# Peeling of the software-pipeline driver's first trips, and the first-use waits on DMA completion semaphores, in all dense and edge phases

A Trainium2 kernel in raw Bass, reviewed for correctness before it was run.

## The reference

~~~python
import numpy as np
import jax
import jax.numpy as jnp
def _softmax(x, axis=-1):
    return jax.nn.softmax(x, axis=axis)
def _gelu(x):
    return jax.nn.gelu(x, approximate=True)
def _silu(x):
    return jax.nn.silu(x)
def _sigmoid(x):
    return jax.nn.sigmoid(x)
def _layernorm(x, axis=-1, eps=1e-05):
    m = jnp.mean(x, axis=axis, keepdims=True)
    v = jnp.var(x, axis=axis, keepdims=True)
    return (x - m) / jnp.sqrt(v + eps)
def _scatter_add(tgt, idx, src, axis=0):
    return tgt.at[idx].add(src)
def _segment_sum(src, seg, n):
    return jax.ops.segment_sum(src, seg, n)
kernel_name = 'mk_gnn_preln_d4_gnn_r32_c33542'
def setup_inputs(seed: int=0):
    np.random.seed(seed)
    _w = jnp.asarray
    def _rec_inputs():
        import jax
        import jax.numpy as jnp
        _gk = jax.random.key(seed)
        x = -0.000202 + 1 * jax.random.normal(jax.random.fold_in(_gk, 1), (50000, 128), jnp.float32)
        src = jax.random.randint(jax.random.fold_in(_gk, 2), (25000,), 0, 50000, jnp.int32)
        dst = jnp.minimum((50000 * jax.random.uniform(jax.random.fold_in(_gk, 3), (25000,)) ** 2.0).astype(jnp.int32), 49999)
        _o = jnp.argsort(dst, stable=True)
        src = src[_o]
        dst = dst[_o]
        edge_attr_128 = -8.513e-05 + 0.999844 * jax.random.normal(jax.random.fold_in(_gk, 12), (25000, 128), jnp.float32)
        edge_weight = jax.random.uniform(jax.random.fold_in(_gk, 14), (25000,), jnp.float32, 0.0, 0.999999)
        return (x, src, dst, edge_attr_128, edge_weight)
    x, src, dst, edge_attr_128, edge_weight = _rec_inputs()
    def _L0_gnn_setup():
        import jax, jax.numpy as jnp
        import numpy as np
        N = 50000
        E = 18750
        IN_CH = 128
        HEADS = 8
        HEAD_DIM = 16
        OUT_CH = 128
        NEG_SLOPE = 0.2
        LN_EPS = 1e-05
        key = jax.random.key(seed)
        ks = jax.random.split(key, 9)
        x = jax.random.normal(ks[0], (N, IN_CH), dtype=jnp.float32)
        edge_index = jax.random.randint(ks[1], (2, E), 0, N, dtype=jnp.int64)
        lin_w = jax.random.normal(ks[2], (HEADS * HEAD_DIM, IN_CH), dtype=jnp.float32) * 0.05
        att_src = jax.random.normal(ks[3], (1, HEADS, HEAD_DIM), dtype=jnp.float32) * 0.1
        att_dst = jax.random.normal(ks[4], (1, HEADS, HEAD_DIM), dtype=jnp.float32) * 0.1
        gat_bias = jnp.zeros((HEADS * HEAD_DIM,), dtype=jnp.float32)
        proj_w = jax.random.normal(ks[5], (OUT_CH, HEADS * HEAD_DIM), dtype=jnp.float32) * 0.05
        proj_b = jnp.zeros((OUT_CH,), dtype=jnp.float32)
        ln_gamma = jnp.ones((OUT_CH,), dtype=jnp.float32)
        ln_beta = jnp.zeros((OUT_CH,), dtype=jnp.float32)
        return {'x': x, 'edge_index': edge_index, 'lin_w': lin_w, 'att_src': att_src, 'att_dst': att_dst, 'gat_bias': gat_bias, 'proj_w': proj_w, 'proj_b': proj_b, 'ln_gamma': ln_gamma, 'ln_beta': ln_beta}
    _L0_gnn_all = _L0_gnn_setup()
    _L0_gnn_in = {k: v for k, v in _L0_gnn_all.items() if k in ('lin_w', 'att_src', 'att_dst', 'gat_bias', 'proj_w', 'proj_b', 'ln_gamma', 'ln_beta')}
    del _L0_gnn_all
    def _L1_gnn_setup():
        import jax, jax.numpy as jnp
        import numpy as np
        N, E, D, G, H, O = (10000, 20000, 128, 128, 512, 128)
        def mish(x):
            return x * jnp.tanh(jax.nn.softplus(x))
        key = jax.random.key(seed)
        ks = jax.random.split(key, 10)
        nodes = jax.random.normal(ks[0], (N, D), dtype=jnp.float32)
        edges = jax.random.normal(ks[1], (E, D), dtype=jnp.float32)
        globals_g = jax.random.normal(ks[2], (1, G), dtype=jnp.float32)
        senders = jax.random.randint(ks[3], (E,), 0, N)
        receivers = jax.random.randint(ks[4], (E,), 0, N)
        lim_e = np.sqrt(6.0 / (D + D)).astype(np.float32)
        W_e_k = jax.random.uniform(ks[5], (D, D), jnp.float32, -lim_e, lim_e)
        W_e_b = jnp.zeros((D,), jnp.float32)
        eps = jnp.zeros((1, 1), jnp.float32)
        lim1 = np.sqrt(6.0 / (D + G + H)).astype(np.float32)
        W1 = jax.random.uniform(ks[6], (D + G, H), jnp.float32, -lim1, lim1)
        b1 = jnp.zeros((H,), jnp.float32)
        lim2 = np.sqrt(6.0 / (H + O)).astype(np.float32)
        W2 = jax.random.uniform(ks[7], (H, O), jnp.float32, -lim2, lim2)
        b2 = jnp.zeros((O,), jnp.float32)
        return {'nodes': nodes, 'edges': edges, 'globals_g': globals_g, 'W_e_k': W_e_k, 'W_e_b': W_e_b, 'eps': eps, 'W1': W1, 'b1': b1, 'W2': W2, 'b2': b2, 'senders': senders, 'receivers': receivers}
    _L1_gnn_all = _L1_gnn_setup()
    _L1_gnn_in = {k: v for k, v in _L1_gnn_all.items() if k in ('globals_g', 'W_e_k', 'W_e_b', 'eps', 'W1', 'b1', 'W2', 'b2')}
    del _L1_gnn_all
    def _L2_gnn_setup():
        import jax, jax.numpy as jnp
        import numpy as np
        N_VAR, N_FAC, N_EDGE, D = (3125, 50000, 31250, 128)
        key = jax.random.key(seed)
        ks = jax.random.split(key, 8)
        return {'variables': jax.random.normal(ks[0], (N_VAR, D), dtype=jnp.float32), 'factors': jax.random.normal(ks[1], (N_FAC, D), dtype=jnp.float32), 'senders': jax.random.randint(ks[2], (N_EDGE,), 0, N_VAR), 'receivers': jax.random.randint(ks[3], (N_EDGE,), 0, N_FAC), 'Wm': jax.random.normal(ks[4], (2 * D, D), dtype=jnp.float32) * (1.0 / np.sqrt(2 * D)), 'bm': jnp.zeros((D,), dtype=jnp.float32), 'Wc': jax.random.normal(ks[5], (2 * D, D), dtype=jnp.float32) * (1.0 / np.sqrt(2 * D)), 'bc': jnp.zeros((D,), dtype=jnp.float32)}
    _L2_gnn_all = _L2_gnn_setup()
    _L2_gnn_in = {k: v for k, v in _L2_gnn_all.items() if k in ('factors', 'Wm', 'bm', 'Wc', 'bc')}
    del _L2_gnn_all
    def _L3_gnn_setup():
        import jax, jax.numpy as jnp
        import numpy as np
        N = 3125
        E = 50000
        D_IN = 128
        D_OUT = 128
        LN_EPS = 1e-05
        key = jax.random.key(seed)
        ks = jax.random.split(key, 5)
        features = jax.random.normal(ks[0], (N, D_IN), dtype=jnp.float32)
        adj_indices = jax.random.randint(ks[1], (2, E), 0, N, dtype=jnp.int64)
        adj_values = jax.random.uniform(ks[2], (E,), dtype=jnp.float32)
        weight = jax.random.normal(ks[3], (D_IN, D_OUT), dtype=jnp.float32) * (1.0 / np.sqrt(D_IN))
        bias = jax.random.normal(ks[4], (1, D_OUT), dtype=jnp.float32) * 0.1
        ln_gamma = jnp.ones((D_OUT,), dtype=jnp.float32)
        ln_beta = jnp.zeros((D_OUT,), dtype=jnp.float32)
        return {'features': features, 'adj_indices': adj_indices, 'adj_values': adj_values, 'weight': weight, 'bias': bias, 'ln_gamma': ln_gamma, 'ln_beta': ln_beta}
    _L3_gnn_all = _L3_gnn_setup()
    _L3_gnn_in = {k: v for k, v in _L3_gnn_all.items() if k in ('weight', 'bias', 'ln_gamma', 'ln_beta')}
    del _L3_gnn_all
    return {'x': x, 'src': src, 'dst': dst, 'edge_attr_128': edge_attr_128, 'edge_weight': edge_weight, 'L0_gnn_lin_w': _L0_gnn_in['lin_w'], 'L0_gnn_att_src': _L0_gnn_in['att_src'], 'L0_gnn_att_dst': _L0_gnn_in['att_dst'], 'L0_gnn_gat_bias': _L0_gnn_in['gat_bias'], 'L0_gnn_proj_w': _L0_gnn_in['proj_w'], 'L0_gnn_proj_b': _L0_gnn_in['proj_b'], 'L0_gnn_ln_gamma': _L0_gnn_in['ln_gamma'], 'L0_gnn_ln_beta': _L0_gnn_in['ln_beta'], 'L1_gnn_globals_g': _L1_gnn_in['globals_g'], 'L1_gnn_W_e_k': _L1_gnn_in['W_e_k'], 'L1_gnn_W_e_b': _L1_gnn_in['W_e_b'], 'L1_gnn_eps': _L1_gnn_in['eps'], 'L1_gnn_W1': _L1_gnn_in['W1'], 'L1_gnn_b1': _L1_gnn_in['b1'], 'L1_gnn_W2': _L1_gnn_in['W2'], 'L1_gnn_b2': _L1_gnn_in['b2'], 'L2_gnn_factors': _L2_gnn_in['factors'], 'L2_gnn_Wm': _L2_gnn_in['Wm'], 'L2_gnn_bm': _L2_gnn_in['bm'], 'L2_gnn_Wc': _L2_gnn_in['Wc'], 'L2_gnn_bc': _L2_gnn_in['bc'], 'L3_gnn_weight': _L3_gnn_in['weight'], 'L3_gnn_bias': _L3_gnn_in['bias'], 'L3_gnn_ln_gamma': _L3_gnn_in['ln_gamma'], 'L3_gnn_ln_beta': _L3_gnn_in['ln_beta']}
def reference(x, src, dst, edge_attr_128, edge_weight, L0_gnn_lin_w, L0_gnn_att_src, L0_gnn_att_dst, L0_gnn_gat_bias, L0_gnn_proj_w, L0_gnn_proj_b, L0_gnn_ln_gamma, L0_gnn_ln_beta, L1_gnn_globals_g, L1_gnn_W_e_k, L1_gnn_W_e_b, L1_gnn_eps, L1_gnn_W1, L1_gnn_b1, L1_gnn_W2, L1_gnn_b2, L2_gnn_factors, L2_gnn_Wm, L2_gnn_bm, L2_gnn_Wc, L2_gnn_bc, L3_gnn_weight, L3_gnn_bias, L3_gnn_ln_gamma, L3_gnn_ln_beta):
    import jax
    import jax.numpy as jnp
    def _L0_gnn_ref(x, edge_index, lin_w, att_src, att_dst, gat_bias, proj_w, proj_b, ln_gamma, ln_beta):
        import jax, jax.numpy as jnp
        import numpy as np
        N = 50000
        E = 18750
        IN_CH = 128
        HEADS = 8
        HEAD_DIM = 16
        OUT_CH = 128
        NEG_SLOPE = 0.2
        LN_EPS = 1e-05
        n = x.shape[0]
        h = (x @ lin_w.T).reshape(n, HEADS, HEAD_DIM)
        a_src = (h * att_src).sum(-1)
        a_dst = (h * att_dst).sum(-1)
        loops = jnp.arange(n, dtype=edge_index.dtype)
        src = jnp.concatenate([edge_index[0], loops])
        dst = jnp.concatenate([edge_index[1], loops])
        logits = jax.nn.leaky_relu(a_src[src] + a_dst[dst], NEG_SLOPE)
        seg_max = jax.ops.segment_max(logits, dst, num_segments=n)
        e = jnp.exp(logits - seg_max[dst])
        denom = jax.ops.segment_sum(e, dst, num_segments=n)
        alpha = e / denom[dst]
        agg = jax.ops.segment_sum(h[src] * alpha[:, :, None], dst, num_segments=n)
        gat_out = agg.reshape(n, HEADS * HEAD_DIM) + gat_bias
        out = gat_out @ proj_w.T + proj_b
        mu = out.mean(-1, keepdims=True)
        var = ((out - mu) ** 2).mean(-1, keepdims=True)
        out = (out - mu) * jax.lax.rsqrt(var + LN_EPS) * ln_gamma + ln_beta
        return out
    def _L1_gnn_ref(nodes, edges, globals_g, W_e_k, W_e_b, eps, W1, b1, W2, b2, senders, receivers):
        import jax, jax.numpy as jnp
        import numpy as np
        N, E, D, G, H, O = (10000, 20000, 128, 128, 512, 128)
        def mish(x):
            return x * jnp.tanh(jax.nn.softplus(x))
        n = nodes.shape[0]
        sent = nodes[senders]
        e = mish(sent + edges @ W_e_k + W_e_b)
        agg = jax.ops.segment_sum(e, receivers, num_segments=n)
        h = (1.0 + eps) * nodes + agg
        g = jnp.broadcast_to(globals_g, (n, globals_g.shape[-1]))
        h = jnp.concatenate([h, g], axis=-1)
        h = jax.nn.relu(h @ W1 + b1) @ W2 + b2
        return h
    def _L2_gnn_ref(variables, factors, senders, receivers, Wm, bm, Wc, bc):
        import jax, jax.numpy as jnp
        import numpy as np
        N_VAR, N_FAC, N_EDGE, D = (3125, 50000, 31250, 128)
        x_i = variables[senders]
        x_j = factors[receivers]
        x = jnp.concatenate([x_i, x_j], axis=-1)
        msg = jax.nn.relu(x @ Wm + bm)
        agg = jax.ops.segment_sum(msg, senders, num_segments=variables.shape[0])
        h = jnp.concatenate([variables, agg], axis=-1)
        h = jax.nn.relu(h @ Wc + bc)
        return variables + h
    def _L3_gnn_ref(features, adj_indices, adj_values, weight, bias, ln_gamma, ln_beta):
        import jax, jax.numpy as jnp
        import numpy as np
        N = 3125
        E = 50000
        D_IN = 128
        D_OUT = 128
        LN_EPS = 1e-05
        h = features @ weight
        row, col = (adj_indices[0], adj_indices[1])
        msg = adj_values[:, None] * h[col]
        agg = jax.ops.segment_sum(msg, row, num_segments=features.shape[0])
        x = jax.nn.elu(agg + bias)
        mu = jnp.mean(x, axis=-1, keepdims=True)
        var = jnp.mean(jnp.square(x - mu), axis=-1, keepdims=True)
        return (x - mu) * jax.lax.rsqrt(var + LN_EPS) * ln_gamma + ln_beta
    edge_index = jnp.stack([src, dst])
    h = jnp.maximum(_layernorm(x, axis=-1), 0.0)
    x = x + _L0_gnn_ref(h, edge_index, L0_gnn_lin_w, L0_gnn_att_src, L0_gnn_att_dst, L0_gnn_gat_bias, L0_gnn_proj_w, L0_gnn_proj_b, L0_gnn_ln_gamma, L0_gnn_ln_beta)
    h = jnp.maximum(_layernorm(x, axis=-1), 0.0)
    x = x + _L1_gnn_ref(h, edge_attr_128, L1_gnn_globals_g, L1_gnn_W_e_k, L1_gnn_W_e_b, L1_gnn_eps, L1_gnn_W1, L1_gnn_b1, L1_gnn_W2, L1_gnn_b2, src, dst)
    h = jnp.maximum(_layernorm(x, axis=-1), 0.0)
    x = x + _L2_gnn_ref(h, L2_gnn_factors, src, dst, L2_gnn_Wm, L2_gnn_bm, L2_gnn_Wc, L2_gnn_bc)
    h = jnp.maximum(_layernorm(x, axis=-1), 0.0)
    x = x + _L3_gnn_ref(h, edge_index, edge_weight, L3_gnn_weight, L3_gnn_bias, L3_gnn_ln_gamma, L3_gnn_ln_beta)
    return x
_drawn_inputs = setup_inputs
def setup_inputs(seed=0):
    import zlib
    import numpy as np
    out = dict(_drawn_inputs(seed))
    spreads = {'L0_gnn_gat_bias': (0.0, 0.1),
     'L0_gnn_proj_b': (0.0, 0.1),
     'L0_gnn_ln_gamma': (1.0, 0.2),
     'L0_gnn_ln_beta': (0.0, 0.1),
     'L1_gnn_W_e_b': (0.0, 0.384),
     'L1_gnn_b1': (0.0, 0.1),
     'L1_gnn_b2': (0.0, 0.1),
     'L2_gnn_bm': (0.0, 0.8),
     'L2_gnn_bc': (0.0, 0.321),
     'L3_gnn_ln_gamma': (1.0, 0.2),
     'L3_gnn_ln_beta': (0.0, 0.1)}
    factors = {'L0_gnn_att_src': 3.886, 'L0_gnn_att_dst': 8.0}
    for name, (base, spread) in spreads.items():
        noise = np.random.default_rng([zlib.crc32(name.encode()), seed]).standard_normal(out[name].shape)
        drawn = base * np.exp(spread * noise) if base else spread * noise
        out[name] = jnp.asarray(drawn.astype(out[name].dtype))
    for name, factor in factors.items():
        out[name] = (out[name] * factor).astype(out[name].dtype)
    return out
~~~

## The kernel before

This version passed the check below.

Parts that the change does not touch are left out, as marked.

~~~python
import concourse.bass as bass
from concourse import mybir
from contextlib import ExitStack
F32, I32, BF16 = mybir.dt.float32, mybir.dt.int32, mybir.dt.bfloat16
ALU = mybir.AluOpType
ACT = mybir.ActivationFunctionType
P = 128
D = 128
N, E = 50000, 25000
HEADS, HD = 8, 16
HID = 512
SLOTS = 4
BLK = P * SLOTS
NBLK = 98
NPAD = NBLK * BLK
TILES = 196
EPAD = TILES * P
GROUPS = 50
SROWS = (GROUPS + 2) * BLK + 16
PAD_ROWS = SROWS - EPAD
AW = D + 2 * HEADS
XW = D + 2
LO = 256
LN_EPS = 1e-5
SKIP = 1.0e6
LOWEST = -3.0e38
class Tally:
    def __init__(self, eng, sem, per):
        self.eng, self.sem, self.per = eng, sem, per
    def begin(self, turn):
        self.base, self.n = turn * self.per, 0
    def inc(self, instruction):
        self.n += 1
        instruction.then_inc(self.sem, 1)
    def wait(self):
        self.eng.wait_ge(self.sem, self.base + self.n)
    def end(self):
        assert self.n == self.per, f"per must be {self.n}"
def tables(nc):
    def dram(name, rows, cols):
        return nc.dram_tensor(name, (rows, cols), F32).ap()
# ... lines 42 to 59 left out
def prepare(nc, a, w):
    with ExitStack() as c:
        loaded, folded, vec, step = (c.enter_context(nc.semaphore(n)) for n in
                                     ("w_loaded", "w_folded", "w_vec", "w_step"))
        ps = c.enter_context(nc.psum_tensor("w_ps", [P, 4, 512], F32))
        att = c.enter_context(nc.sbuf_tensor("w_att", [P, 2], F32))
        attm = c.enter_context(nc.sbuf_tensor("w_attm", [P, 2 * HEADS], F32))
        linw = c.enter_context(nc.sbuf_tensor("w_linw", [P, D], F32))
        gatb = c.enter_context(nc.sbuf_tensor("w_gatb", [P, D], F32))
        projb = c.enter_context(nc.sbuf_tensor("w_projb", [P, D], F32))
        w1b = c.enter_context(nc.sbuf_tensor("w_w1b", [P, HID], F32))
        glob = c.enter_context(nc.sbuf_tensor("w_glob", [P, 1], F32))
        b1 = c.enter_context(nc.sbuf_tensor("w_b1", [P, 4], F32))
        block = new_block(nc, c, [loaded, folded, vec, step])
        loads = [(w["ident"][:, :], a["ident"]), (w["hmask"][:, :], a["hmask"]), (w["expand"][:, :], a["expand"]),
                 (w["wl"][:, 0:D], a["linwT"]), (w["proj"][:, :], a["projT"]), (linw[:, :], a["linw"]),
# ... lines 76 to 88 left out
        def _(dve):
            nc.vector.memset(w["eps"][:, :], LN_EPS)
            dve.wait_ge(loaded, 16 * len(loads))
            for k in range(2):
                nc.vector.tensor_scalar(attm[:, k * HEADS:(k + 1) * HEADS], w["hmask"][:, :], att[:, k:k + 1], None,
                                        ALU.mult).then_inc(vec, 1)
            nc.vector.tensor_scalar(w["eps1"][:, :], w["eps1"][:, :], 1.0, None, ALU.add).then_inc(step, 1)
            dve.wait_ge(folded, 1)
            nc.vector.tensor_copy(w["wl"][:, D:AW], ps[:, 0, 0:2 * HEADS])
            nc.vector.tensor_tensor(w["c0"][:, :], ps[:, 1, 0:D], projb[:, :], ALU.add)
            nc.vector.tensor_tensor(w["b1"][:, :], ps[:, 2, 0:4], b1[:, :], ALU.add).then_inc(step, 1)
            dve.wait_ge(step, 2)
        @block.tensor
        def _(pe):
# ... lines 103 to 109 left out
def sort_edges(nc, a, w, t, which):
    col, row = a[which + "_col"], a[which + "_row"]
    out = t["by_dst" if which == "dst" else "by_src"]
    STEPS = TILES // SLOTS
    with ExitStack() as c:
        def sb(name, shape, dt=F32):
            return c.enter_context(nc.sbuf_tensor(f"s{which}_{name}", shape, dt))
        sems = []
        def sem(name):
            sems.append(c.enter_context(nc.semaphore(f"s{which}_{name}")))
# ... lines 120 to 126 left out
        incl, start = sb("incl", [P, 2, LO]), sb("start", [P, 2, LO])
        count = sb("count", [P, 2, 2, LO])
        rowsum, scr = sb("rowsum", [P, 2]), sb("scr", [P, 2, SLOTS, LO], BF16)
        occ, prev, pos, posi = sb("occ", [P, SLOTS]), sb("prev", [P, TILES]), sb("pos", [P, TILES]), sb("posi", [P, TILES], I32)
# ... lines 131 to 133 left out
        cnt_ps = c.enter_context(nc.psum_tensor(f"s{which}_cnt", [P, 2, LO], F32))
        look_ps = c.enter_context(nc.psum_tensor(f"s{which}_look", [P, 2, 512], F32))
        base_ps = c.enter_context(nc.psum_tensor(f"s{which}_base", [P, 512], F32))
        loaded, vec, hots, counted, seeded, base_ok = (sem(n) for n in ("loaded", "vec", "hots", "counted", "seeded", "base"))
        rows_in, rows_free, hot_t, updated, copied, looked, picked = (sem(n) for n in
            ("rows_in", "rows_free", "hot_t", "updated", "copied", "looked", "picked"))
        p4_ready, gate, posrdy = (sem(n) for n in ("p4_ready", "gate", "posrdy"))
        sent = w["dma"][0:2]
        sems += sent
# ... lines 143 to 245 left out
        def _(act):
            with act.Fori(0, TILES, 2) as i:
                for u in range(2):
                    act.wait_ge(updated, SLOTS + i + u)
                    act.wait_ge(seeded, 1)
                    act.wait_ge(looked, SLOTS + i + u - 1)
                    nc.scalar.activation(count[:, u, :, :], cnt_ps[:, :, :], ACT.Copy).then_inc(copied, 1)
        @block.tensor
        def _(pe):
# ... lines 255 to 269 left out
            pe.wait_ge(vec, 4)
            nc.tensor.matmul(base_ps[:, 0:2], tri[:, 1, :], rowsum[:, :], start=True, stop=True)
            nc.tensor.matmul(base_ps[:, 1:2], tri[:, 2, :], rowsum[:, 0:1], start=False, stop=True,
                             skip_group_check=True).then_inc(base_ok, 1)
            pe.wait_ge(vec, 6)
            nc.tensor.matmul(cnt_ps[:, :, :], w["ident"][:, :], start[:, :, :], start=True, stop=True).then_inc(seeded, 1)
            with pe.Fori(0, STEPS) as i:
                pe.wait_ge(hot_t, i + 1)
                for j in range(SLOTS):
                    pe.wait_ge(copied, i * SLOTS + j + 1)
                    pe.wait_ge(picked, i * SLOTS + j + 1)
                    for k in range(2):
                        last = nc.tensor.matmul(look_ps[:, j % 2, 0:LO], oh_t[:, k, j * P:(j + 1) * P],
                                                count[:, j % 2, k, :], start=(k == 0), stop=(k == 1))
                    last.then_inc(looked, 1)
                    pe.wait_ge(hots, TILES + i * SLOTS + j + 1)
                    count_tile(j).then_inc(updated, 1)
AHEAD = 4
def done(eng, sem, g, before=0):
    eng.wait_ge(sem, g + (AHEAD + 1 - before))
def pipelined(eng, stages, count, unroll):
    longest = max(lag for _, lag in stages)
    turns = (count - longest) // unroll
    def step(tau, i):
        for stage, lag in stages:
            at = tau - lag
            if i is None:
                if 0 <= at < count:
                    stage(at, at // unroll, at % unroll)
            else:
                stage(i * unroll + at, i + at // unroll, at % unroll)
    for tau in range(longest):
        step(tau, None)
    with eng.Fori(0, turns) as i:
        for u in range(unroll):
            step(longest + u, i)
    for tau in range(longest + turns * unroll, count + longest):
        step(tau, None)
class Phase:
    def __init__(self, nc, ctx, name):
        self.nc, self.ctx, self.name, self.steps, self.all = nc, ctx, name, [], []
        self.gate = self.sem("gate")
    def sb(self, name, shape, dt=F32):
        return self.ctx.enter_context(self.nc.sbuf_tensor(f"{self.name}_{name}", shape, dt))
    def ps(self, name, shape):
        return self.ctx.enter_context(self.nc.psum_tensor(f"{self.name}_{name}", shape, F32))
    def sem(self, name):
        self.all.append(self.ctx.enter_context(self.nc.semaphore(f"{self.name}_{name}")))
        return self.all[-1]
    def dma(self, w, n):
        first = sum(s in w["dma"] for s in self.all)
        self.all += w["dma"][first:first + n]
        return w["dma"][first:first + n]
    def sems(self, name, n):
        return [self.sem(f"{name}{k}") for k in range(n)]
    def step(self, *names):
        made = [self.sem(n) for n in names]
        self.steps += made
        return made
    def apart(self, eng):
        eng.sem_inc(self.gate, 1)
    def start(self, eng):
        for s in self.steps:
            eng.sem_inc(s, AHEAD)
def transposes4(nc, out, src, ident):
    for j in range(SLOTS):
        last = nc.tensor.transpose(out[:, j * P:(j + 1) * P], src[:, j, 0:D], ident[:, :])
    return last
def stats4(ph, tally, src, st, mv):
# ... lines 339 to 342 left out
    tally.wait()
    ph.apart(tally.eng)
    for j in range(SLOTS):
        last = nc.vector.bn_aggr(mv[:, j, :], st[:, j, :])
# ... lines 347 to 351 left out
def attention_inputs(nc, a, w, t):
    with ExitStack() as c:
# ... lines 354 to 357 left out
        psT, psO = ph.ps("psT", [P, 2, BLK]), ph.ps("psO", [P, 2, SLOTS, LO])
        loaded, stored = ph.sems("loaded", 2), ph.dma(w, 2)
        s_stat, s_sd, s_rs, s_h, s_tr, s_hT, s_mm, s_o = ph.step("stat", "sd", "rs", "h", "tr", "hT", "mm", "o")
        ch1, ch2 = ph.sems("ch", 2)
        block = new_block(nc, c, ph.all)
# ... lines 363 to 370 left out
        def _(pool):
            def store(g, q, b):
                done(pool, s_o, g)
                pool.dma_start(blocks4(t["att"], g * BLK), o[:, b]).then_inc(stored[b], 16)
                pool.dma_start(blocks4(t["gat"], g * BLK), o[:, b, :, 0:D]).then_inc(stored[b], 16)
            pipelined(pool, [(store, 0)], NBLK, 2)
            for b in range(2):
                pool.wait_ge(stored[b], 16 * NBLK)
        @block.vector
        def _(dve):
            c1, c2 = Tally(dve, ch1, 1), Tally(dve, ch2, 1)
            def stats(g, q, b):
                dve.wait_ge(loaded[b], q * 16 + 16)
                done(dve, s_rs, g, 2)
                done(dve, s_sd, g, 2)
                c1.begin(g)
                stats4(ph, c1, x[:, b], st[:, b], mv[:, b]).then_inc(s_stat, 1)
                c1.end()
            def scale(g, q, b):
                done(dve, s_sd, g)
                done(dve, s_h, g, 2)
                c2.begin(g)
                c2.inc(nc.vector.reciprocal(rs[:, b, :], sd[:, b, :]))
                c2.wait()
                nc.vector.scalar_tensor_tensor(nm[:, b, :], mv[:, b, :, 0], -1.0, rs[:, b, :], ALU.mult, ALU.mult).then_inc(s_rs, 1)
                c2.end()
            def evacuate(g, q, b):
                done(dve, s_mm, g)
                dve.wait_ge(stored[b], q * 32)
                nc.vector.tensor_copy(o[:, b], psO[:, b, :, 0:AW]).then_inc(s_o, 1)
            pipelined(dve, [(scale, 1), (stats, 0), (evacuate, 2)], NBLK, 2)
        @block.scalar
        def _(act):
            def deviation(g, q, b):
                done(act, s_stat, g)
                done(act, s_rs, g, 2)
                nc.scalar.activation(sd[:, b, :], mv[:, b, :, 1], ACT.Sqrt, bias=w["eps"][:, :]).then_inc(s_sd, 1)
            def relu(g, q, b):
                done(act, s_rs, g)
                done(act, s_tr, g, 2)
                normalise4(nc, h[:, b], x[:, b], lambda j: rs[:, b, j:j + 1], lambda j: nm[:, b, j:j + 1], ACT.Relu).then_inc(s_h, 1)
            def evacuate(g, q, b):
                done(act, s_tr, g)
                done(act, s_mm, g, 2)
                nc.scalar.activation(hT[:, b], psT[:, b], ACT.Copy).then_inc(s_hT, 1)
            pipelined(act, [(deviation, 0), (relu, 1), (evacuate, 2)], NBLK, 2)
        @block.tensor
        def _(pe):
            def turn(g, q, b):
# ... lines 420 to 429 left out
def attention_outputs(nc, a, w, t):
    with ExitStack() as c:
# ... lines 432 to 436 left out
        psT, psO = ph.ps("psT", [P, 2, BLK]), ph.ps("psO", [P, 2, BLK])
        loaded, stored = ph.sems("loaded", 2), ph.dma(w, 2)
        s_xb, s_tr, s_gT, s_mm, s_st1, s_sd1, s_rs1, s_y, s_st2, s_sd2, s_xo = ph.step(
            "xb", "tr", "gT", "mm", "st1", "sd1", "rs1", "y", "st2", "sd2", "xo")
        ch1, ch2, ch3, ch4 = ph.sems("ch", 4)
# ... lines 442 to 452 left out
        def _(pool):
# ... lines 454 to 457 left out
            def store(g, q, b):
                done(pool, s_xo, g)
                pool.dma_start(blocks4(t["x1"], g * BLK), xo[:, b]).then_inc(stored[b], 16)
            pipelined(pool, [(shift, 0), (store, 2)], NBLK, 2)
            for b in range(2):
                pool.wait_ge(stored[b], 16 * (NBLK // 2))
        @block.vector
        def _(dve):
            c1, c2, c3, c4 = Tally(dve, ch1, 2), Tally(dve, ch2, 1), Tally(dve, ch3, 3), Tally(dve, ch4, 1)
            def first(g, q, b):
                done(dve, s_mm, g)
                done(dve, s_y, g, 2)
                done(dve, s_rs1, g, 2)
                c1.begin(g)
                c1.inc(nc.vector.tensor_tensor(o[:, b], psO[:, b].rearrange("p (j d) -> p j d", j=SLOTS),
                                        w["c0"][:, :].unsqueeze(1).to_broadcast([P, SLOTS, D]), ALU.add))
                c1.wait()
                stats4(ph, c1, o[:, b], st[:, 0, b], mv[:, 0, b]).then_inc(s_st1, 1)
                c1.end()
            def scale(g, q, b):
                done(dve, s_sd1, g)
                c2.begin(g)
                c2.inc(nc.vector.reciprocal(rs[:, b, :], sd[:, 0, b, :]))
                c2.wait()
                nc.vector.scalar_tensor_tensor(nm[:, b, :], mv[:, 0, b, :, 0], -1.0, rs[:, b, :], ALU.mult, ALU.mult).then_inc(s_rs1, 1)
                c2.end()
            def second(g, q, b):
                done(dve, s_y, g)
                done(dve, s_xb, g)
                dve.wait_ge(stored[b], q * 16)
                c3.begin(g)
                c3.inc(nc.vector.tensor_tensor(y[:, b], y[:, b], w["g0"][:, :].unsqueeze(1).to_broadcast([P, SLOTS, D]), ALU.mult))
                c3.wait()
                c3.inc(nc.vector.tensor_tensor(xo[:, b, :, 0:D], y[:, b], xb[:, b], ALU.add))
                c3.wait()
                stats4(ph, c3, xo[:, b], st[:, 1, b], mv[:, 1, b]).then_inc(s_st2, 1)
                c3.end()
            def finish(g, q, b):
                done(dve, s_sd2, g)
                c4.begin(g)
                c4.inc(nc.vector.reciprocal(xo[:, b, :, D:D + 1], sd[:, 1, b, :].unsqueeze(2)))
                c4.wait()
                nc.vector.scalar_tensor_tensor(xo[:, b, :, D + 1:XW], mv[:, 1, b, :, 0:1], -1.0, xo[:, b, :, D:D + 1], ALU.mult, ALU.mult).then_inc(s_xo, 1)
                c4.end()
            pipelined(dve, [(finish, 2), (scale, 1), (first, 0), (second, 1)], NBLK, 2)
        @block.scalar
        def _(act):
            def evacuate(g, q, b):
                done(act, s_tr, g)
                done(act, s_mm, g, 2)
# ... lines 508 to 532 left out
def mlp(nc, a, w, t):
    with ExitStack() as c:
# ... lines 535 to 538 left out
        psT, psH, psO = ph.ps("psT", [P, 2, BLK]), ph.ps("psH", [P, 4, BLK]), ph.ps("psO", [P, 2, BLK])
        loaded, stored = ph.sems("loaded", 2), ph.dma(w, 2)
        s_xb, s_h, s_hh, s_tr, s_hT, s_up, s_ra, s_rv, s_mm, s_st, s_sd, s_xo = ph.step(
            "xb", "h", "hh", "tr", "hT", "up", "ra", "rv", "mm", "st", "sd", "xo")
        up2 = ph.sem("up2")
        ch1, ch2 = ph.sems("ch", 2)
        block = new_block(nc, c, ph.all)
# ... lines 546 to 556 left out
        def _(pool):
# ... lines 558 to 561 left out
            def store(g, q, b):
                done(pool, s_xo, g)
                pool.dma_start(blocks4(t["x2"], g * BLK), xo[:, b]).then_inc(stored[b], 16)
            pipelined(pool, [(shift, 0), (store, 2)], NBLK, 2)
            for b in range(2):
                pool.wait_ge(stored[b], 16 * (NBLK // 2))
        @block.vector
        def _(dve):
            c1, c2 = Tally(dve, ch1, 2), Tally(dve, ch2, 1)
            def combine(g, q, b):
                done(dve, s_h, g)
                done(dve, s_tr, g, 2)
                nc.vector.scalar_tensor_tensor(hh[:, b], h[:, b], w["eps1"][:, :], ag[:, b], ALU.mult, ALU.add).then_inc(s_hh, 1)
            def evacuate(g, q, b):
                done(dve, s_tr, g)
                done(dve, s_up, g, 2)
                nc.vector.tensor_copy(hT[:, b], psT[:, b]).then_inc(s_hT, 1)
            def relu(g, q, b):
                done(dve, s_up, g)
                done(dve, s_mm, g, 2)
                for k in (2, 3):
                    last = nc.vector.tensor_scalar(r[:, b, k], psH[:, k], w["b1"][:, k:k + 1], 0.0, ALU.add, ALU.max)
                last.then_inc(s_rv, 1)
            def add(g, q, b):
                done(dve, s_mm, g)
                done(dve, s_xb, g)
                done(dve, s_sd, g, 2)
                dve.wait_ge(stored[b], q * 16)
                c1.begin(g)
                c1.inc(nc.vector.tensor_tensor(xo[:, b, :, 0:D], psO[:, b].rearrange("p (j d) -> p j d", j=SLOTS), xb[:, b], ALU.add))
                c1.wait()
                stats4(ph, c1, xo[:, b], st[:, b], mv[:, b]).then_inc(s_st, 1)
                c1.end()
            def finish(g, q, b):
                done(dve, s_sd, g)
                c2.begin(g)
                c2.inc(nc.vector.reciprocal(xo[:, b, :, D:D + 1], sd[:, b, :].unsqueeze(2)))
                c2.wait()
                nc.vector.scalar_tensor_tensor(xo[:, b, :, D + 1:XW], mv[:, b, :, 0:1], -1.0, xo[:, b, :, D:D + 1], ALU.mult, ALU.mult).then_inc(s_xo, 1)
                c2.end()
            pipelined(dve, [(finish, 3), (combine, 0), (relu, 1), (evacuate, 0), (add, 2)], NBLK, 2)
        @block.scalar
        def _(act):
            def node(g, q, b):
                act.wait_ge(loaded[b], q * 32 + 32)
                done(act, s_hh, g, 2)
                normalise4(nc, h[:, b], x[:, b], lambda j: x[:, b, j, D:D + 1], lambda j: x[:, b, j, D + 1:XW], ACT.Relu).then_inc(s_h, 1)
            def relu(g, q, b):
# ... lines 610 to 645 left out
def factor_update(nc, a, w, t):
    with ExitStack() as c:
# ... lines 648 to 651 left out
        psT, psA, psO = ph.ps("psT", [P, 2, BLK]), ph.ps("psA", [P, 2, BLK]), ph.ps("psO", [P, 2, BLK])
        loaded, stored = ph.sems("loaded", 2), ph.dma(w, 2)
        s_h, s_xh, s_ta, s_th, s_aT, s_hT, s_mm, s_st, s_sd, s_xo = ph.step("h", "xh", "ta", "th", "aT", "hT", "mm", "st", "sd", "xo")
        ch1, ch2 = ph.sems("ch", 2)
        block = new_block(nc, c, ph.all)
# ... lines 657 to 666 left out
        def _(pool):
            def add(g, q, b):
                done(pool, s_h, g)
                done(pool, s_st, g, 2)
                nc.gpsimd.tensor_tensor(xh[:, b], x[:, b, :, 0:D], h[:, b], ALU.add).then_inc(s_xh, 1)
            def store(g, q, b):
                done(pool, s_xo, g)
                pool.dma_start(blocks4(t["x3"], g * BLK), xo[:, b]).then_inc(stored[b], 16)
            pipelined(pool, [(add, 0), (store, 2)], NBLK, 2)
            for b in range(2):
                pool.wait_ge(stored[b], 16 * (NBLK // 2))
        @block.vector
        def _(dve):
            c1, c2 = Tally(dve, ch1, 3), Tally(dve, ch2, 1)
            def evacuate(g, q, b):
                done(dve, s_ta, g)
                done(dve, s_mm, g, 2)
                nc.vector.tensor_copy(aT[:, b], psA[:, b]).then_inc(s_aT, 1)
            def add(g, q, b):
                done(dve, s_mm, g)
                done(dve, s_xh, g)
                done(dve, s_sd, g, 2)
                dve.wait_ge(stored[b], q * 16)
                c1.begin(g)
                c1.inc(nc.vector.tensor_tensor(o[:, b], psO[:, b].rearrange("p (j d) -> p j d", j=SLOTS),
                                        w["bc"][:, :].unsqueeze(1).to_broadcast([P, SLOTS, D]), ALU.add))
                c1.wait()
                c1.inc(nc.vector.scalar_tensor_tensor(xo[:, b, :, 0:D], o[:, b], 0.0, xh[:, b], ALU.max, ALU.add))
                c1.wait()
                stats4(ph, c1, xo[:, b], st[:, b], mv[:, b]).then_inc(s_st, 1)
                c1.end()
            def finish(g, q, b):
                done(dve, s_sd, g)
                c2.begin(g)
                c2.inc(nc.vector.reciprocal(xo[:, b, :, D:D + 1], sd[:, b, :].unsqueeze(2)))
                c2.wait()
                nc.vector.scalar_tensor_tensor(xo[:, b, :, D + 1:XW], mv[:, b, :, 0:1], -1.0, xo[:, b, :, D:D + 1], ALU.mult, ALU.mult).then_inc(s_xo, 1)
                c2.end()
            pipelined(dve, [(finish, 2), (evacuate, 0), (add, 1)], NBLK, 2)
        @block.scalar
        def _(act):
            def node(g, q, b):
                act.wait_ge(loaded[b], q * 32 + 32)
# ... lines 710 to 739 left out
def graph_output(nc, a, w, t, out):
    with ExitStack() as c:
# ... lines 742 to 747 left out
        psT, psO = ph.ps("psT", [P, 2, BLK]), ph.ps("psO", [P, 2, BLK])
        loaded, stored = ph.sems("loaded", 2), ph.dma(w, 2)
        s_xb, s_tr, s_aT, s_mm, s_z, s_zm, s_e, s_st, s_ve, s_rs, s_nm, s_y, s_xo = ph.step(
            "xb", "tr", "aT", "mm", "z", "zm", "e", "st", "ve", "rs", "nm", "y", "xo")
        ch1, ch2 = ph.sems("ch", 2)
        s_half = ph.sem("half")
        block = new_block(nc, c, ph.all)
        @block.sync
# ... lines 756 to 764 left out
        def _(pool):
# ... lines 766 to 785 left out
            def store(g, q, b):
                done(pool, s_xo, g)
                pool.dma_start(blocks4(out, g * BLK), xo[:, b]).then_inc(stored[b], 16)
            pipelined(pool, [(clip, 0), (shift, 0), (power, 1), (store, 3)], NBLK, 2)
            for b in range(2):
                pool.wait_ge(stored[b], 16 * (NBLK // 2))
        @block.vector
        def _(dve):
# ... lines 794 to 796 left out
                done(dve, s_zm, g, 2)
                done(dve, s_e, g, 2)
                nc.vector.tensor_tensor(z[:, b].rearrange("p (j d) -> p j d", j=SLOTS), psO[:, b].rearrange("p (j d) -> p j d", j=SLOTS),
                                        w["b3"][:, :].unsqueeze(1).to_broadcast([P, SLOTS, D]), ALU.add).then_inc(s_z, 1)
            def elu(g, q, b):
                done(dve, s_e, g)
                done(dve, s_y, g, 2)
                done(dve, s_nm, g, 2)
                c1.begin(g)
                c1.inc(nc.vector.scalar_tensor_tensor(u[:, b], e[:, b].rearrange("p (j d) -> p j d", j=SLOTS), -1.0,
                                               rz[:, b].rearrange("p (j d) -> p j d", j=SLOTS), ALU.add, ALU.add))
                c1.wait()
                stats4(ph, c1, u[:, b], st[:, b], mv[:, b]).then_inc(s_st, 1)
                c1.end()
            def scale(g, q, b):
                done(dve, s_rs, g)
                nc.vector.scalar_tensor_tensor(nm[:, b, :], mv[:, b, :, 0], -1.0, rs[:, b, :], ALU.mult, ALU.mult).then_inc(s_nm, 1)
            def add(g, q, b):
                done(dve, s_y, g)
                done(dve, s_xb, g)
                dve.wait_ge(stored[b], q * 16)
                c2.begin(g)
                c2.inc(nc.vector.tensor_tensor(y[:, b], y[:, b], w["g3"][:, :].unsqueeze(1).to_broadcast([P, SLOTS, D]), ALU.mult))
                c2.wait()
                nc.vector.tensor_tensor(xo[:, b], y[:, b], xb[:, b], ALU.add).then_inc(s_xo, 1)
                c2.end()
            pipelined(dve, [(scale, 2), (elu, 1), (bias, 0), (add, 2)], NBLK, 2)
        @block.scalar
        def _(act):
            def evacuate(g, q, b):
                done(act, s_tr, g)
                done(act, s_mm, g, 2)
                nc.scalar.activation(aT[:, b], psT[:, b], ACT.Copy).then_inc(s_aT, 1)
            def exponential(g, q, b):
                done(act, s_z, g)
                done(act, s_st, g, 2)
                nc.scalar.activation(rz[:, b], z[:, b], ACT.Relu)
                done(act, s_zm, g)
                nc.scalar.activation(e[:, b], zm[:, b], ACT.Exp).then_inc(s_e, 1)
            def normalise(g, q, b):
                done(act, s_nm, g)
# ... lines 838 to 853 left out
def clear_sums(nc, t):
    with ExitStack() as c:
        zero = c.enter_context(nc.sbuf_tensor("z_zero", [P, 8 * D], F32))
        ready, cleared = c.enter_context(nc.semaphore("z_ready")), c.enter_context(nc.semaphore("z_cleared"))
# ... lines 858 to 869 left out
class Edges(Phase):
    def __init__(self, nc, ctx, w, name, table, key, first, second, widths):
# ... lines 872 to 876 left out
        self.got = [self.sb(f"got{k}", [P, 2, SLOTS, n]) for k, n in enumerate(widths)]
        self.kr, self.flag = self.sb("kr", [P, 2, BLK + 1]), self.sb("flag", [P, 2, BLK])
        self.sums, self.rows = self.sb("sums", [P, 2, BLK]), self.sb("rows", [P, 2, SLOTS, D])
        self.psK, self.psB = self.ps("psK", [P, BLK]), self.ps("psB", [P, BLK])
        self.loaded, self.gathered, self.scattered = self.sems("loaded", 4), self.dma(w, 2), self.dma(w, 4)
        self.own, self.init = self.sem("own"), self.sem("init")
        self.s_idx, self.s_k, self.s_kr, self.s_flag, self.s_msg, self.s_scan, self.s_back, self.s_rows = self.step(
            "idx", "k", "kr", "flag", "msg", "scan", "back", "rows")
    def load(self, sp, users):
        def stage(g, q, m):
            for s in users:
                done(sp, s, g, 4)
            sp.dma_start(self.rec[:, m], self.table[bass.ds(g * BLK, BLK), :].rearrange("(j p) f -> p j f", p=P)).then_inc(self.loaded[m], 16)
            sp.dma_start(self.nxt[:, m], self.table[bass.ds(g * BLK + 1, BLK), self.key:self.key + 1].rearrange("(j p) f -> p (j f)", p=P),
                         allow_slow_non_contiguous=True).then_inc(self.loaded[m], 16)
        return stage
    def indices(self, dve):
        nc, tally = self.nc, Tally(dve, self.own, 1)
        def stage(g, q, m):
            dve.wait_ge(self.loaded[m], q * 32 + 32)
            dve.wait_ge(self.scattered[m], q * 16 * SLOTS)
            done(dve, self.s_idx, g, 1)
            tally.begin(g)
            for k, field in enumerate(self.fields):
                if field is not None:
                    nc.vector.tensor_copy(self.index[:, m, k], self.rec[:, m, :, field])
            tally.inc(nc.vector.tensor_tensor(self.same[:, m], self.nxt[:, m], self.rec[:, m, :, self.key], ALU.is_equal))
            tally.wait()
            nc.vector.scalar_tensor_tensor(self.index[:, m, 2], self.same[:, m], SKIP, self.rec[:, m, :, self.key],
                                           ALU.mult, ALU.add).then_inc(self.s_idx, 1)
            tally.end()
        return stage
    def flags(self, dve):
        def stage(g, q, m):
            b = m % 2
            done(dve, self.s_kr, g)
            done(dve, self.s_scan, g, 2)
            self.nc.vector.tensor_tensor(self.flag[:, b], self.kr[:, b, 1:BLK + 1], self.kr[:, b, 0:BLK], ALU.is_equal).then_inc(self.s_flag, 1)
        return stage
    def clear(self, dve):
        self.nc.vector.memset(self.kr[:, 1, BLK:BLK + 1], -1.0)
        self.nc.vector.memset(self.sums[:, 1, BLK - 1:BLK], 0.0).then_inc(self.init, 1)
        dve.wait_ge(self.init, 1)
    def evacuate(self, dve):
        def stage(g, q, m):
            b = m % 2
            done(dve, self.s_back, g)
            dve.wait_ge(self.scattered[(m + 2) % 4], (q + m // 2) * 16 * SLOTS)
            self.nc.vector.tensor_copy(self.rows[:, b], self.psB[:, :].rearrange("p (j d) -> p j d", j=SLOTS)).then_inc(self.s_rows, 1)
        return stage
    def run_pool(self, pool, tables, target, users):
        nc = self.nc
        limits = [pool.to_reg(x.shape[0] - 1) for x in tables]
        last = pool.to_reg(NPAD - 1)
        def gather(g, q, m):
            b = m % 2
            done(pool, self.s_idx, g)
            for s in users:
                done(pool, s, g, 2)
            self.apart(pool)
            for k, x in enumerate(tables):
                for j in range(SLOTS):
                    nc.gpsimd.indirect_dma_start(self.got[k][:, b, j, :], None, x,
                                                 bass.IndirectOffsetOnAxis(ap=self.index[:, m, k, j:j + 1], axis=0),
                                                 bounds_check=limits[k], oob_is_err=True).then_inc(self.gathered[b], 16)
        def scatter(g, q, m):
            done(pool, self.s_rows, g)
            self.apart(pool)
            for j in range(SLOTS):
                nc.gpsimd.indirect_dma_start(target, bass.IndirectOffsetOnAxis(ap=self.index[:, m, 2, j:j + 1], axis=0),
                                             self.rows[:, m % 2, j, :], None, bounds_check=last, oob_is_err=False
                                             ).then_inc(self.scattered[m], 16)
        pipelined(pool, [(gather, 0), (scatter, 2)], GROUPS, 4)
        for b in range(2):
            pool.wait_ge(self.gathered[b], 16 * SLOTS * len(tables) * (GROUPS // 2))
        for m in range(4):
            pool.wait_ge(self.scattered[m], 16 * SLOTS * ((GROUPS + 3 - m) // 4))
    def arrived(self, eng, q, m, tables):
        eng.wait_ge(self.gathered[m % 2], (2 * q + m // 2 + 1) * 16 * SLOTS * tables)
    def key_rows(self, pe):
        def stage(g, q, m):
# ... lines 958 to 982 left out
def message_edges(nc, a, w, t, layer):
    with ExitStack() as c:
# ... lines 985 to 998 left out
        psE, psH, psZ = ph.ps("psE", [P, BLK]), ph.ps("psH", [P, BLK]), ph.ps("psZ", [P, 2, BLK])
        s_h, s_hw, s_te, s_bT, s_th, s_hT, s_z, s_zb, s_zc, s_ex = ph.step("h", "hw", "te", "bT", "th", "hT", "z", "zb", "zc", "ex")
        ch = ph.sem("ch")
        block = new_block(nc, c, ph.all)
        @block.sync
# ... lines 1004 to 1125 left out
def attention_edges(nc, a, w, t):
    with ExitStack() as c:
# ... lines 1128 to 1136 left out
        psS, psD = ph.ps("psS", [P, SLOTS, HEADS]), ph.ps("psD", [P, SLOTS, HEADS])
        s_v, s_vT, s_m, s_d, s_r, s_mT, s_lm, s_p, s_ph, s_mm, s_rS = ph.step("v", "vT", "m", "d", "r", "mT", "lm", "p", "phs", "mm", "rS")
        ch1, ch2, ch3 = ph.sems("ch", 3)
        block = new_block(nc, c, ph.all)
# ... lines 1141 to 1152 left out
        def _(dve):
# ... lines 1154 to 1192 left out
                for k in range(2):
                    last = nc.vector.tensor_tensor(lm[:, b, k], lg[:, b, k], psS[:, :, :], ALU.subtract)
                last.then_inc(s_lm, 1)
                done(dve, s_p, g)
                done(dve, s_mm, g, 2)
                nc.vector.tensor_tensor(split(phs[:, b]), split(ph.got[0][:, b, :, 0:D]), heads(p_[:, b, 0]), ALU.mult).then_inc(s_ph, 1)
                c2.end()
            def scan(g, q, m):
                b = m % 2
                done(dve, s_mm, g)
                done(dve, s_rS, g)
                done(dve, ph.s_scan, g, 1)
                done(dve, ph.s_back, g, 2)
                nc.vector.tensor_tensor_scan(dsum[:, b], r[:, b], psP[0:HEADS, :], dsum[:, 1 - b, BLK - 1:BLK], ALU.mult, ALU.add)
                nc.vector.tensor_tensor_scan(ph.sums[:, b], rS[:, b], psM[:, :], ph.sums[:, 1 - b, BLK - 1:BLK],
                                             ALU.mult, ALU.add).then_inc(ph.s_scan, 1)
            def finish(g, q, m):
                b = m % 2
                done(dve, ph.s_back, g)
                done(dve, ph.s_rows, g, 1)
                dve.wait_ge(ph.scattered[(m + 2) % 4], (q + m // 2) * 16 * SLOTS)
                c3.begin(g)
                nc.vector.tensor_tensor(dn[:, b], psD[:, :, :], p_[:, b, 1], ALU.add)
                c3.inc(nc.vector.tensor_tensor(split(t1[:, b]), split(ph.got[1][:, b, :, 0:D]), heads(p_[:, b, 1]), ALU.mult))
                c3.wait()
                nc.vector.reciprocal(rd[:, b], dn[:, b])
                c3.inc(nc.vector.tensor_tensor(t2[:, b], t1[:, b], ph.psB[:, :].rearrange("p (j d) -> p j d", j=SLOTS), ALU.add))
                c3.wait()
                nc.vector.tensor_tensor(split(ph.rows[:, b]), split(t2[:, b]), heads(rd[:, b]), ALU.mult).then_inc(ph.s_rows, 1)
                c3.end()
            pipelined(dve, [(ph.indices(dve), 0), (scan, 2), (ph.flags(dve), 1), (logits, 1), (finish, 2), (maximum, 1)], GROUPS, 4)
        @block.scalar
        def _(act):
            def decay(g, q, m):
                b = m % 2
                done(act, s_d, g)
                done(act, ph.s_scan, g, 2)
                nc.scalar.activation(r[:, b], d[:, b, 1], ACT.Exp).then_inc(s_r, 1)
            def weights(g, q, m):
                b = m % 2
                done(act, s_lm, g)
# ... lines 1234 to 1275 left out
def program(nc, a, out):
    t = tables(nc)
    with ExitStack() as c:
        def sb(name, shape):
            return c.enter_context(nc.sbuf_tensor("k_" + name, shape, F32))
# ... lines 1281 to 1286 left out
        w["dma"] = [c.enter_context(nc.semaphore(f"pool_dma{k}")) for k in range(6)]
# ... lines 1288 to 1300 left out
def kernel(**inputs):
# ... lines 1302 to 1304 left out
    v = {k: np.asarray(x) for k, x in inputs.items()}
    def rows(x, count, fill=0):
        full = np.full((count,) + x.shape[1:], fill, x.dtype)
        full[:x.shape[0]] = x
        return full
# ... lines 1310 to 1318 left out
    arrays = {
# ... lines 1320 to 1323 left out
        "sentinel": np.tile(np.array([[N, N, 0, 0]], np.float32), (PAD_ROWS, 1)),
# ... lines 1325 to 1338 left out
    a = {n: nc.dram_tensor(f"in_{n}", x.shape, mybir.dt.from_np(x.dtype), kind="ExternalInput").ap() for n, x in arrays.items()}
    out = nc.dram_tensor("out_x", (NPAD, D), F32, kind="ExternalOutput").ap()
# ... lines 1341 to 1344 left out
~~~

## The change

The pipeline driver unrolls one extra turn ahead of its hardware loop, so that every stage's first pass over its rotating buffers is emitted with plain integer indices. A new helper, `reused`, emits a buffer-reuse wait only when there is an earlier transfer to wait for, and leaves out waits whose target is zero. Inside the loop the turn index is then at least one for every stage, so every remaining reuse wait has a positive target. The order of work on each engine and the number of trips are meant to stay as they were.

~~~diff
--- before.py
+++ after.py
@@ -286,25 +286,29 @@
                     count_tile(j).then_inc(updated, 1)
 AHEAD = 4
 def done(eng, sem, g, before=0):
     eng.wait_ge(sem, g + (AHEAD + 1 - before))
+def reused(eng, sem, value):
+    if not (isinstance(value, int) and value == 0):
+        eng.wait_ge(sem, value)
 def pipelined(eng, stages, count, unroll):
     longest = max(lag for _, lag in stages)
-    turns = (count - longest) // unroll
+    head = longest + unroll
+    turns = (count - head) // unroll
     def step(tau, i):
         for stage, lag in stages:
             at = tau - lag
             if i is None:
                 if 0 <= at < count:
                     stage(at, at // unroll, at % unroll)
             else:
                 stage(i * unroll + at, i + at // unroll, at % unroll)
-    for tau in range(longest):
+    for tau in range(head):
         step(tau, None)
     with eng.Fori(0, turns) as i:
         for u in range(unroll):
-            step(longest + u, i)
-    for tau in range(longest + turns * unroll, count + longest):
+            step(head + u, i)
+    for tau in range(head + turns * unroll, count + longest):
         step(tau, None)
 class Phase:
     def __init__(self, nc, ctx, name):
         self.nc, self.ctx, self.name, self.steps, self.all = nc, ctx, name, [], []
@@ -395,9 +399,9 @@
                 nc.vector.scalar_tensor_tensor(nm[:, b, :], mv[:, b, :, 0], -1.0, rs[:, b, :], ALU.mult, ALU.mult).then_inc(s_rs, 1)
                 c2.end()
             def evacuate(g, q, b):
                 done(dve, s_mm, g)
-                dve.wait_ge(stored[b], q * 32)
+                reused(dve, stored[b], q * 32)
                 nc.vector.tensor_copy(o[:, b], psO[:, b, :, 0:AW]).then_inc(s_o, 1)
             pipelined(dve, [(scale, 1), (stats, 0), (evacuate, 2)], NBLK, 2)
         @block.scalar
         def _(act):
@@ -483,9 +487,9 @@
                 c2.end()
             def second(g, q, b):
                 done(dve, s_y, g)
                 done(dve, s_xb, g)
-                dve.wait_ge(stored[b], q * 16)
+                reused(dve, stored[b], q * 16)
                 c3.begin(g)
                 c3.inc(nc.vector.tensor_tensor(y[:, b], y[:, b], w["g0"][:, :].unsqueeze(1).to_broadcast([P, SLOTS, D]), ALU.mult))
                 c3.wait()
                 c3.inc(nc.vector.tensor_tensor(xo[:, b, :, 0:D], y[:, b], xb[:, b], ALU.add))
@@ -585,9 +589,9 @@
             def add(g, q, b):
                 done(dve, s_mm, g)
                 done(dve, s_xb, g)
                 done(dve, s_sd, g, 2)
-                dve.wait_ge(stored[b], q * 16)
+                reused(dve, stored[b], q * 16)
                 c1.begin(g)
                 c1.inc(nc.vector.tensor_tensor(xo[:, b, :, 0:D], psO[:, b].rearrange("p (j d) -> p j d", j=SLOTS), xb[:, b], ALU.add))
                 c1.wait()
                 stats4(ph, c1, xo[:, b], st[:, b], mv[:, b]).then_inc(s_st, 1)
@@ -685,9 +689,9 @@
             def add(g, q, b):
                 done(dve, s_mm, g)
                 done(dve, s_xh, g)
                 done(dve, s_sd, g, 2)
-                dve.wait_ge(stored[b], q * 16)
+                reused(dve, stored[b], q * 16)
                 c1.begin(g)
                 c1.inc(nc.vector.tensor_tensor(o[:, b], psO[:, b].rearrange("p (j d) -> p j d", j=SLOTS),
                                         w["bc"][:, :].unsqueeze(1).to_broadcast([P, SLOTS, D]), ALU.add))
                 c1.wait()
@@ -813,9 +817,9 @@
                 nc.vector.scalar_tensor_tensor(nm[:, b, :], mv[:, b, :, 0], -1.0, rs[:, b, :], ALU.mult, ALU.mult).then_inc(s_nm, 1)
             def add(g, q, b):
                 done(dve, s_y, g)
                 done(dve, s_xb, g)
-                dve.wait_ge(stored[b], q * 16)
+                reused(dve, stored[b], q * 16)
                 c2.begin(g)
                 c2.inc(nc.vector.tensor_tensor(y[:, b], y[:, b], w["g3"][:, :].unsqueeze(1).to_broadcast([P, SLOTS, D]), ALU.mult))
                 c2.wait()
                 nc.vector.tensor_tensor(xo[:, b], y[:, b], xb[:, b], ALU.add).then_inc(s_xo, 1)
@@ -893,9 +897,9 @@
     def indices(self, dve):
         nc, tally = self.nc, Tally(dve, self.own, 1)
         def stage(g, q, m):
             dve.wait_ge(self.loaded[m], q * 32 + 32)
-            dve.wait_ge(self.scattered[m], q * 16 * SLOTS)
+            reused(dve, self.scattered[m], q * 16 * SLOTS)
             done(dve, self.s_idx, g, 1)
             tally.begin(g)
             for k, field in enumerate(self.fields):
                 if field is not None:
@@ -920,9 +924,9 @@
     def evacuate(self, dve):
         def stage(g, q, m):
             b = m % 2
             done(dve, self.s_back, g)
-            dve.wait_ge(self.scattered[(m + 2) % 4], (q + m // 2) * 16 * SLOTS)
+            reused(dve, self.scattered[(m + 2) % 4], (q + m // 2) * 16 * SLOTS)
             self.nc.vector.tensor_copy(self.rows[:, b], self.psB[:, :].rearrange("p (j d) -> p j d", j=SLOTS)).then_inc(self.s_rows, 1)
         return stage
     def run_pool(self, pool, tables, target, users):
         nc = self.nc
@@ -1209,9 +1213,9 @@
             def finish(g, q, m):
                 b = m % 2
                 done(dve, ph.s_back, g)
                 done(dve, ph.s_rows, g, 1)
-                dve.wait_ge(ph.scattered[(m + 2) % 4], (q + m // 2) * 16 * SLOTS)
+                reused(dve, ph.scattered[(m + 2) % 4], (q + m // 2) * 16 * SLOTS)
                 c3.begin(g)
                 nc.vector.tensor_tensor(dn[:, b], psD[:, :, :], p_[:, b, 1], ALU.add)
                 c3.inc(nc.vector.tensor_tensor(split(t1[:, b]), split(ph.got[1][:, b, :, 0:D]), heads(p_[:, b, 1]), ALU.mult))
                 c3.wait()
~~~

## The check

The check is the build for the chip, then a run in the instruction-level simulator with its race detector on. The run must end, and the outputs must be finite and agree with the reference within bounds. The ways it can end:

A. it passes
B. a data race: two accesses to the same memory (SBUF, PSUM or DRAM) that nothing orders, a PSUM bank conflict among them
C. a semaphore race: a wait that different increments can meet, or an increment or clear that is not ordered with a wait and can change what the wait sees
D. deadlock or hang: instructions wait on each other for ever, whether the build finds the cycle, the simulator stops, or the run times out
E. NaN or inf turns up in an output or on the way
F. wrong values: finite, but they differ from the reference by more than the check allows
G. a read of memory that was never written or still holds another tile's data, or an access out of bounds
H. the build refuses the kernel: no space, an operand or instruction that the hardware rules do not allow, or a check of the builder such as low-precision accumulation
I. the chip stops the program with an error

## The review, before the run

**Trip coverage in `pipelined` (highest risk, since every phase uses it).** The head runs tau 0 to `head - 1`, the loop runs `turns * unroll` steps, and the tail runs up to `count + longest`.
- NBLK=98, unroll 2, longest 0: head 2, 48 turns, empty tail.
- Longest 2: head 4, 47 turns (tau 4..97), tail 98..99.
- Longest 3: head 5, 46 turns (tau 5..96), tail 97..100.
- GROUPS=50, unroll 4, longest 2: head 6, 11 turns (tau 6..49), tail 50..51.

Each tau occurs once and in the old order. The last loop tau is `head + turns*unroll - 1`, at most `count - 1`, so the loop needs no `0 <= at < count` guard. At the low end `head + u - lag >= unroll`, so `at` is never negative.

**Slot parity.** The loop passes `at % unroll` with g = `i*unroll + at`. These agree modulo `unroll` even when head is odd, as in `mlp` (head 5). The turn `i + at // unroll` equals g // unroll.

**Is a needed wait dropped?** `reused` skips only a Python integer equal to 0. In the loop `at // unroll >= 1`, so q is at least 1 and the value is a positive runtime expression.
- `attention_inputs` `evacuate`: g=0,1 skip. g=2 waits for 32 on `stored[0]`, which is both stores of g=0 ("att" and "gat").
- `second` and the three `add` stages: g=0,1 skip. g=2 waits for 16, which is the one store of g=0.
- `indices`: `index` has a slot for each m in 0..3, so g=0..3 skip. g=4 waits for 64, which is four scatters of 16.
- `evacuate` and `finish` in the edge phases: g=0,1 skip. g=2 has q=0, m=2, so `(q + m // 2) * 16 * SLOTS` = 64 on `scattered[0]`, and this wait is kept. g=4 waits for 64 on `scattered[2]`, which is group 2.

The skipped waits guard buffers with no earlier transfer in the phase. A wait for zero could not order anything there.

**Increments against waits.** No `then_inc` was added or removed. The pool's closing waits still match: 16*98 for two stores on 49 blocks per slot, 16*49 for one store, and `16 * SLOTS * ((GROUPS + 3 - m) // 4)` for scatters. `Tally.begin(g)` accepts a static or a dynamic turn, and its base is unchanged. `done` starts from AHEAD=4, so its smallest target, with before=4 and g=0, is 1. That is already met by `start`.

**Deadlock.** Per-engine order is unchanged and only waits that were always true are gone. No new cycle can form, even though engines peel different numbers of steps.

**Same-engine hazards and races.** Each changed site still has `done(...)` or `loaded` waits before its first instruction. Tally waits inside stages are untouched. The `apart` calls before `bn_aggr`, gathers and scatters are also untouched. At the changed sites PSUM bank order rests on the `done` waits, which keep their runtime values.

**Static indices in new places.** Pipelines with longest 0 and NBLK trips, such as `pipelined(pool, [(store, 0)], NBLK, 2)`, formerly had neither head nor tail and were always dynamic. They now call `blocks4(t["att"], g * BLK)` with an integer. Other stores already did so in their tails, and `Edges.load` ran groups at the end statically if it is a lag-0 pipeline. Shapes and dtypes do not change.

**Semaphores shared between phases.** `w["dma"]` is reused by every phase. The first-trip waits were for zero, so they never established that a clear had happened. That stays with `new_block`, which is not shown but unchanged.

**Numerics and uninitialised reads.** The arithmetic is the same. `clear` still seeds `kr[:, 1, BLK:BLK + 1]` and the last column of `sums[:, 1]`, and the stage that reads g=0 keeps its place.

**Least trusted place:** stages in the omitted lines that run in lag-0 NBLK pipelines and now receive integers for the first time. Larger straight-line code is a minor second concern.

Chances: A 89%, B 2%, C 3%, D 2%, E 0.5%, F 1%, G 0.5%, H 1.5%, I 0.5%.
Forecast: A.

## The result

The version passed the check.

## Which parts matter

Each of these was run through the same check:

- the change without its part at lines 399 to 487 (from `dve.wait_ge(stored[b], q * 32)`) of the kernel before: passed the check
- the change without its part at lines 589 to 689 (from `dve.wait_ge(stored[b], q * 16)`) of the kernel before: passed the check

## Why

The change rewrites the trips of `pipelined` and drops waits whose target is the integer zero. Neither alters which instruction depends on which.

**Trip coverage.** `head = longest + unroll` moves one loop turn into the prologue.
- For NBLK=98, unroll 2 and longest 2, the head covers tau 0–3. 47 turns cover 4–97, and the tail covers 98–99.
- Before the change the head was 0–1 and 48 turns covered 2–97, with the same tail.
- For GROUPS=50, unroll 4 and longest 2, the head is 0–5, 11 turns cover 6–49, and the tail is 50–51.

Each tau occurs once and in order. A loop still starting from `longest + u` would have repeated the last `unroll` peeled trips and left out the `unroll` trips before the tail (not run).

**Buffer slots.** In the loop, `at = tau - lag` is at least `unroll`, because no lag exceeds `longest`. So `i + at // unroll` starts at one or more, and `at % unroll` still matches the group number modulo `unroll`.

**The skip tests the target, not the turn.** This is the place where a small slip could have dropped a wait with a positive target. `finish` calls `reused(dve, ph.scattered[(m + 2) % 4], (q + m // 2) * 16 * SLOTS)`.
- Groups 0 and 1 have target 0 and skip. No scatter has yet read their slots of `rows`.
- Group 2 has q=0 and m=2, so its target is 64 on `scattered[0]`, the four scatters of group 0. It reuses `rows` slot 0, and the wait is emitted.
- Skipping on q == 0 would have dropped the waits of groups 2 and 3. In `attention_edges` an earlier wait in the same DVE trip covers them: `indices` of group 4, which stands ahead of `finish` of group 2, waits for 64 on `scattered[0]`, and `indices` of group 5 does the same on `scattered[1]` for group 3. Where `Edges.evacuate` is used, its place against `indices` is not printed, so whether DVE could there overwrite `rows` while scatters still read it is open (not run).

**Dense stages.** `stored[b]` gets two stores per block in `attention_inputs`, so group 2 waits for `q * 32` = 32. It gets one store in the other dense phases, so group 2 waits for 16. The store of group 2 cannot supply that count early: it first waits with `done(pool, s_o, g)` or `done(pool, s_xo, g)`, which the same DVE stage, or a later one, signals.

**Loop values.** Inside the loop the target is built on `i`, so `isinstance(value, int)` is meant to be false and the wait stays. If the loop expression counted as an integer, only an exact zero would be lost, and q is at least one there.

**What the runs decide.** With the plain waits restored in `attention_inputs` and `attention_outputs`, the check passed. With them restored at the `mlp` and `factor_update` sites, it passed again. So at those four sites the zero-target waits are neither needed nor harmful under the new driver.

**What stays open.** No run restored the waits in `graph_output` or in the edge phases, and none kept `reused` with the old driver. The stages in the omitted lines are covered only by the passing runs, not by reading. What the change gains in time is not shown.

## On a chip

The pass does not show the chip's timing or the effect of the longer straight-line code; nothing shown measures either. The kept waits ask for the total of all increments issued so far on their semaphore (32, 16 or 64 for the first reuse). The Trainium skill, page "DMA: Bandwidth & Descriptors", says that only the full count means the data has landed, so on the code and that page the reuse order should carry over; no chip run is shown.

## The review in hindsight

The review forecast A, and the version passed. The deciding step was working the skip out by value: "g=2 has q=0, m=2, so `(q + m // 2) * 16 * SLOTS` = 64 on `scattered[0]`, and this wait is kept." That separates a harmless skip from one that drops a wait with a positive target, and it is the one form of target not proportional to q. The review did not note that in `attention_edges` the wait of `indices` two groups ahead, earlier in the same DVE trip, asks for the same count on the same semaphore.

The trip counts for longest 0, 2 and 3 were also right, and the bound `head + u - lag >= unroll` covers pipelines in the omitted lines as well.

Its remark that a wait for zero "could not order anything there" is borne out at four sites by the two runs with the plain waits restored. Its least trusted place, static indices reaching lag-0 pipelines for the first time, turned out harmless.

One check is thinner than it looks. The review says what each kept wait counts, but does not say outright that no later transfer can meet the same target early. The `done` on `s_o`, `s_xo` or `s_rows` ahead of each store or scatter shows that. No real fault in the reasoning follows from it.

## What to carry to other kernels

When a pipeline driver peels trips, list the tau ranges of head, loop and tail before and after for each longest lag, and check that the slot index still equals the group number modulo the unroll. When waits are dropped on first use, test the wait's own target and not the turn number: an offset such as `m // 2` can make the target positive while the turn is still zero. A wait for zero orders nothing; here, putting such waits back at four sites left the result unchanged.
